# A change to a kernel

A Trainium2 kernel in Tile for eight cores. Each change is traced through the code before it is run; then its result is given, and at the end why.

## The inputs

From the reference program:

~~~python
kernel_name = 'mk_decoder_postln_d1_seqx_r8_54f964'
~~~

The reference program's inputs, by name, type and shape, before any split over the cores:

~~~text
x: bfloat16 [8, 128, 512]
ctx_4096: bfloat16 [8, 128, 512]
L0_attn_w_qkv: bfloat16 [512, 6144]
L0_attn_w_o: bfloat16 [4096, 512]
L0_xattn_Wq: bfloat16 [512, 4096]
L0_xattn_Wk: bfloat16 [512, 1024]
L0_xattn_Wv: bfloat16 [512, 1024]
L0_xattn_Wo: bfloat16 [4096, 512]
L0_xattn_q_norm_w: bfloat16 [128]
L0_xattn_k_norm_w: bfloat16 [128]
L0_ffn_w1q: bfloat16 [1376, 128]
L0_ffn_a1: bfloat16 [2, 512]
L0_ffn_b1: bfloat16 [1376, 2]
L0_ffn_w3q: bfloat16 [1376, 128]
L0_ffn_a3: bfloat16 [2, 512]
L0_ffn_b3: bfloat16 [1376, 2]
L0_ffn_w2q: bfloat16 [512, 344]
L0_ffn_a2: bfloat16 [2, 1376]
L0_ffn_b2: bfloat16 [512, 2]
~~~

## The kernel

This version passes the check below. Parts that the changes do not touch are left out, as marked.

~~~python
# ... lines 1 to 6 stand in the diff
AX = mybir.AxisListType
BF = mybir.dt.bfloat16
F32 = mybir.dt.float32
ALL = [list(range(8))]
NH, NKV, D, S, H = 32, 8, 128, 128, 512
FR = (128, 128, 88)
CH = 344
HT = 64
# ... lines 15 to 48 stand in the diff
    def __init__(self, cap):
        self.ops, self.cap = [], cap
        self.last, self.readers, self.slot = {}, {}, {}
    def op(self, engs, fn, r=(), w=(), a=()):
        i = len(self.ops)
        deps = set()
        for k in r:
            deps.update(self.last[k])
        for k in w:
            deps.update(self.last.get(k, ()))
            deps.update(self.readers.get(k, ()))
        for k in r:
            self.readers.setdefault(k, []).append(i)
        for k in w:
            self.last[k] = [i]
            self.readers[k] = []
        deps.discard(i)
        self.ops.append((fn, deps, list(a), set(r) | set(w)))
    def run(self):
        where, uses, done = {}, {}, set()
        for _, _, a, _ in self.ops:
            for pool, key in a:
                where[key] = pool
        for _, _, _, touch in self.ops:
            for k in touch:
                if k in where:
                    uses[k] = uses.get(k, 0) + 1
        free = {p: list(range(c)) for p, c in self.cap.items()}
        assert len(ORDER) == len(self.ops)
        for x in ORDER:
            i = int(x[1:])
            fn, deps, a, touch = self.ops[i]
            assert deps <= done
            done.add(i)
            for pool, key in a:
                self.slot[key] = free[pool].pop(0)
            fn(ENGINE[x[0]])
            for k in touch:
                if k in where:
                    uses[k] -= 1
                    if not uses[k]:
                        free[where[k]].append(self.slot[k])
def input_shard_spec():
    m = (("core_a", "core_b"), None, None)
    return {
        "x": m,
        "ctx_4096": m,
        "L0_attn_w_o": ("hbm", None),
        "L0_xattn_Wq": (None, "hbm"),
        "L0_xattn_Wk": (None, "hbm"),
        "L0_xattn_Wv": (None, "hbm"),
        "L0_xattn_Wo": ("hbm", None),
    }
def kernel(tc, ins, outs):
    nc = tc.nc
    V, SC, G, PE, SP = nc.vector, nc.scalar, nc.gpsimd, nc.tensor, nc.sync
    pos = np.arange(S)
    rel = pos[:, None] - pos[None, :]
    dist = np.where(rel >= 0, np.sqrt(np.maximum(rel, 0)), 1e30).astype(np.float32)
    dist2 = np.stack([dist, dist / 16.0]).astype(np.float32)
    slopes = [float(2.0 ** (-(h + 1) / 4.0)) for h in range(16)]
    dist_d = nc.inline_tensor(dist2, name="dist_tab")
    ident_d = nc.inline_tensor(np.eye(128, dtype=np.float32), name="ident_tab")
    with (
        tc.sbuf_pool(name="const", bufs=1) as cp,
        tc.sbuf_pool(name="w", bufs=1) as wp,
        tc.sbuf_pool(name="act", bufs=1) as ap,
        tc.sbuf_pool(name="rot", bufs=2) as rp,
        tc.sbuf_pool(name="small", bufs=4) as sp,
        tc.psum_pool(name="pps", bufs=1) as pps,
        tc.psum_pool(name="pacc", bufs=1) as pacc,
    ):
        rcv = [ap.tile([128, 512], BF, name=f"rcv{i}") for i in range(2)]
        rch = [ap.tile([HT, 512], BF, name=f"rch{i}") for i in range(2)]
        rco = [ap.tile([HT, 512], F32, name=f"rco{i}") for i in range(2)]
        every = [[ap.tile([HT, 8, 256], BF, name=f"every{i}{c}") for c in range(2)] for i in range(2)]
        shared = [t[:] for t in rcv + rch + rco + every[0] + every[1]]
        with tc.collective(replica_groups=ALL, shared_outs=shared, sems=8) as cc:
            body(tc, ins, outs, cc, rcv, rch, rco, every, cp, wp, ap, rp, sp, pps, pacc,
                 dist_d, ident_d, slopes)
def body(tc, ins, outs, cc, rcv, rch, rco, every, cp, wp, ap, rp, sp, pps, pacc,
         dist_d, ident_d, slopes):
    nc = tc.nc
    V, SC, G, PE, SP = nc.vector, nc.scalar, nc.gpsimd, nc.tensor, nc.sync
    SC.preload_act_table_set("natural_log_exp_and_others")
    par = SP.partition_id() % 2
    xb = [ap.tile([128, 512], BF, name=f"xb{b}") for b in range(2)]
    cb = [ap.tile([128, 512], BF, name=f"cb{b}") for b in range(2)]
    SC.dma_start(out=xb[0][:], in_=ins["x"][0])
    ident_f = cp.tile([128, 128], F32, name="ident_f")
    SC.dma_start(out=ident_f[:], in_=ident_d[:])
    dist_s = cp.tile([128, 128], F32, name="dist_s")
    wqkv = ins["L0_attn_w_qkv"].rearrange("(k p) c -> p k c", p=128)
    wod = ins["L0_attn_w_o"].rearrange("(h p) c -> p h c", p=128)
    swkv = [wp.tile([128, 4, 2, 256], BF, name=f"swkv{i}") for i in range(2)]
    swq, swo, xwq, xwo = ([None] * 4 for _ in range(4))
    wk = wp.tile([128, 4, 512], BF, name="wk")
    wv = wp.tile([128, 4, 512], BF, name="wv")
    nw = sp.tile([128, 2], BF, name="nw", bufs=1)
    wqd = ins["L0_xattn_Wq"].rearrange("(k p) c -> p k c", p=128)
    wo2d = ins["L0_xattn_Wo"].rearrange("(h p) c -> p h c", p=128)
    def load_skv(i, j):
        SP.dma_start(out=swkv[i][:, :, j, :], in_=wqkv[:, :, bass.ds(par * 512 + (4096 + 1024 * j + 256 * i), 256)])
    def load_w(dst, g, key, src):
        dst[g] = wp.tile([128, 4, 512], BF, name=f"wt{P.slot[key]}")
        SP.dma_start(out=dst[g][:], in_=src)
    def load_dist():
        SP.dma_start(out=dist_s[:], in_=dist_d.rearrange("t p f -> p t f")[:, bass.ds(par, 1), :])
    def load_nw():
        SP.dma_start(out=nw[:, 0:1], in_=ins["L0_xattn_q_norm_w"].rearrange("(p o) -> p o", o=1))
        SP.dma_start(out=nw[:, 1:2], in_=ins["L0_xattn_k_norm_w"].rearrange("(p o) -> p o", o=1))
    fw = {n: wp.tile([128, 4, 3, 128], BF, name=f"fw{n}") for n in ("1", "3")}
    fbx = wp.tile([128, 2, 1376], BF, name="fbx")
    fw2 = wp.tile([128, 4, CH], BF, name="fw2")
    b2T = wp.tile([2, 512], BF, name="b2T")
    a13 = wp.tile([4, 512], BF, name="a13")
    a2 = wp.tile([2, 1376], BF, name="a2")
    G.memset(fbx[:], 0.0)
    def load_ffn(e):
        V.tensor_scalar(out=fw["1"][:, 0:1, 0, 0:1].rearrange("p a b -> p (a b)"), in0=rcv[0][:, 0:1], scalar1=0.0,
                        scalar2=None, op0=ALU.mult)
        for i, n in enumerate(("1", "3")):
            src = ins[f"L0_ffn_w{n}q"].rearrange("(c h) k -> h c k", c=4)
            for j in range(3):
                SP.dma_start(out=fw[n][0 : FR[j], :, j, :], in_=src[j * 128 : j * 128 + FR[j]])
        SP.dma_start(out=fw2[:], in_=ins["L0_ffn_w2q"].rearrange("(c p) k -> p c k", p=128))
        SP.dma_start(out=a13[0:2, :], in_=ins["L0_ffn_a1"][:, :])
        SP.dma_start(out=a13[2:4, :], in_=ins["L0_ffn_a3"][:, :])
        SP.dma_start(out=a2[:], in_=ins["L0_ffn_a2"][:, :])
        with nc.allow_non_contiguous_dma(reason="transposed low-rank factor"):
            for i, n in enumerate(("1", "3")):
                SP.dma_start(out=fbx[2 * i : 2 * i + 2, i, :], in_=ins[f"L0_ffn_b{n}"].rearrange("h r -> r h"))
            SP.dma_start(out=b2T[:], in_=ins["L0_ffn_b2"].rearrange("d r -> r d"))
    ident = cp.tile([128, 128], BF, name="ident")
    ones = cp.tile([128, 1], BF, name="ones")
    mhalf = cp.tile([128, 4], F32, name="mhalf")
    epst = {v: cp.tile([128, 1], F32, name=f"eps{i}") for i, v in enumerate((1e-5, 128e-6))}
    zt = cp.tile([128, 512], BF, name="zt")
    t13s = [ap.tile([128, HT], BF, name=f"t13{b}") for b in range(2)]
    V.memset(zt[:], 0.0)
    V.tensor_copy(out=ident[:], in_=ident_f[:])
    V.memset(ones[:], 1.0)
    V.memset(mhalf[:], -0.5)
    for v, t in epst.items():
        V.memset(t[:], v)
    for b in range(2):
        G.memset(t13s[b][:], 0.0)
# ... lines 196 to 208 left out
    rot = dict(qT=5, sb=2, P=6, Pn=6, PT=4, oT=4, skv=4, kn=4, ksq=1, kk=3, qsq=3, fe=3, gg=3, g2=3, gf=3)
# ... lines 210 to 212 left out
    for n in ("nm", "sm", "r", "bs", "rq", "rst", "kss", "rk", "st", "mv", "lnr"):
        cap[n] = small
    P = Plan(cap)
    T = {}
    def psum(key, shape, dt=F32):
        T[key] = pps.tile(shape, dt, name=f"ps{P.slot[key]}")
        return T[key]
    def buf(name, key, shape, dt=BF):
        pool = sp if name in ("nm", "sm", "r", "bs", "rq", "rst", "kss", "rk", "st", "mv", "lnr") else (
            rp if name in rot else ap)
        T[key] = pool.tile(shape, dt, name=f"{name}_{P.slot[key]}", bufs=1)
        return T[key]
    def copy(e, out, in_, scale=None):
        if e == "ACT":
            SC.activation(out=out, in_=in_, func=A.Copy, scale=1.0 if scale is None else scale)
        elif scale is None:
            V.tensor_copy(out=out, in_=in_)
        else:
            V.tensor_scalar(out=out, in0=in_, scalar1=scale, scalar2=None, op0=ALU.mult)
    def flat(t):
        return t.rearrange("p a b -> p (a b)")
    EV32 = [("ACT", 0.48), ("DVE", 0.6)]
    EV16 = [("DVE", 0.33), ("ACT", 0.48)]
    def ld(key, dur, dst, src):
        P.op(("DMA", dur), lambda e: SP.dma_start(out=dst, in_=src), r=["lead"], w=[key])
    P.op("DMA", lambda e: None, w=["xb0"])
    P.op("DMA", lambda e: None, r=["xb0"], w=["ident"])
    P.op("DMA", lambda e: None, r=["ident"], w=["lead"])
    for i in range(2):
        for j, n in enumerate("kv"):
            P.op("DMA", lambda e, i=i, j=j: load_skv(i, j), r=["lead"], w=[f"w{n}{i}"])
    for g in range(4):
        for key, dst, src in (
# ... lines 246 to 249 left out
        ):
            P.op("DMA", lambda e, g=g, dst=dst, key=key, src=src: load_w(dst, g, key, src), r=["lead"], w=[key],
                 a=[("wt", key)])
    P.op("DMA", lambda e: load_dist(), r=["lead"], w=["dist"])
    P.op("DMA", lambda e: load_nw(), r=["lead"], w=["nw"])
# ... lines 255 to 260 left out
        pk = "p" + dk
# ... lines 262 to 267 left out
    def kv(b, i, split=False):
        w, key, pk = swkv[i], f"kv{b}{i}", f"pkv{b}{i}"
        def pe_k(e):
            ps = psum(pk, [128, 512])
            for j in range(2):
                for k in range(4):
                    PE.matmul(ps[:, j * 128 : j * 128 + 128], w[:, k, 0, j * 128 : j * 128 + 128],
                              xT[b][:, k * 128 : k * 128 + 128], start=k == 0, stop=k == 3)
        def pe_v(e):
            ps = psum(pk + "v", [128, 256]) if split else T[pk][:, 256:512]
            for k in range(4):
                PE.matmul(ps[:] if split else ps, xT[b][:, k * 128 : k * 128 + 128], w[:, k, 1, :],
                          start=k == 0, stop=k == 3)
        P.op("PE", pe_k, r=[f"xT{b}", f"wk{i}", "warm"], w=[pk], a=[("ps", pk)])
        if split:
            def ev_k(e):
                buf("skv", key, [128, 512])
                copy(e, T[key][:, 0:256], T[pk][:, 0:256])
            P.op("ANY", ev_k, r=[pk], w=[key], a=[("skv", key)])
            P.op("PE", pe_v, r=[f"xT{b}", f"wv{i}"], w=[pk + "v"], a=[("ps", pk + "v")])
            P.op("ANY", lambda e: copy(e, T[key][:, 256:512], T[pk + "v"][:]), r=[pk + "v", key],
                 w=[key + "v"])
        else:
            P.op("PE", pe_v, r=[f"xT{b}", f"wv{i}"], w=[pk])
            def ev(e):
                buf("skv", key, [128, 512])
                copy(e, T[key][:], T[pk][:])
            P.op("ANY", ev, r=[pk], w=[key, key + "v"], a=[("skv", key)])
    def qproj(t):
        b, g = UNITS[t]
        cross = t >= 8
        src = x1T[b] if cross else xT[b]
        pk, key = f"pq{t}", f"qT{t}"
        def pe(hs):
            def f(e):
                w = xwq[g] if cross else swq[g]
                if 0 in hs:
                    psum(pk, [128, 512])
                for h in hs:
                    for k in range(4):
                        PE.matmul(T[pk][:, h * 128 : h * 128 + 128], w[:, k, h * 128 : h * 128 + 128],
                                  src[:, k * 128 : k * 128 + 128], start=k == 0, stop=k == 3)
            return f
        rr = [f"x1T{b}", f"xwq{g}"] if cross else [f"xT{b}", f"wq{g}"]
        P.op("PE", pe((0, 1)), r=rr, w=[pk], a=[("ps", pk)])
        P.op("PE", pe((2, 3)), r=rr, w=[pk])
        def ev(e):
            buf("qT", key, [128, 512])
            copy(e, T[key][:], T[pk][:], None if cross else SCL)
        P.op(EV32, ev, r=[pk], w=[key], a=[("qT", key)])
        if cross:
            def sq(e):
                buf("qsq", f"qsq{t}", [128, 512])
                (G if e == "POOL" else V).tensor_tensor(out=T[f"qsq{t}"][:], in0=T[key][:], in1=T[key][:], op=ALU.mult)
            def ss(e):
                psum(f"pss{t}", [128, 4])
                for h in range(4):
                    PE.matmul(T[f"pss{t}"][:, h : h + 1], T[f"qsq{t}"][:, h * 128 : h * 128 + 128], ones[:],
# ... lines 326 to 332 stand in the diff
            buf("rst", rk, [128, 4], F32)
            V.tensor_scalar(out=T[rk][0:p, 0:n], in0=ap_(), scalar1=eps, scalar2=None, op0=ALU.add)
        def pw(e):
            buf(name, key, [128, n], F32)
            G.tensor_tensor(out=T[key][0:p], in0=T[rk][0:p, 0:n], in1=mhalf[0:p, 0:n], op=ALU.pow)
        def ln(e):
            buf("rst", rk, [128, 4], F32)
            SC.activation(out=T[rk][0:p, 0:n], in_=ap_(), func=A.Ln, bias=epst[eps][0:p])
        def ex(e):
            buf(name, key, [128, n], F32)
# ... lines 343 to 349 stand in the diff
    def scale_rows(e, out, in_, r, hs, n):
        if e == "POOL":
            a, z = hs[0], hs[-1] + 1
            G.tensor_tensor(out=out[:, a:z, :], in0=in_[:, a:z, :],
                            in1=r[:, a:z].unsqueeze(2).broadcast_to([128, z - a, n]), op=ALU.mult)
        else:
            for h in hs:
                V.tensor_scalar(out=out[:, h, :], in0=in_[:, h, :], scalar1=r[:, h : h + 1], scalar2=None, op0=ALU.mult)
    def self_unit(t):
        b, g = UNITS[t]
        qk, kk, i = f"qT{t}", f"kv{b}{g // 2}", g % 2
        sk = f"ps{t}"
        def pe_s(e):
            psum(sk, [128, 512])
            for h in range(4):
                PE.matmul(T[sk][:, h * 128 : h * 128 + 128], T[qk][:, h * 128 : h * 128 + 128],
                          T[kk][:, i * 128 : i * 128 + 128], start=True, stop=True)
        P.op("PE", pe_s, r=[qk, kk], w=[sk], a=[("ps", sk)])
        def biased(e):
            buf("sb", f"sb{t}", [128, 4, 128], F32)
            for h in range(4):
                V.scalar_tensor_tensor(out=T[f"sb{t}"][:, h, :], in0=dist_s[:], scalar=-slopes[4 * g + h],
                                       in1=T[sk][:, h * 128 : h * 128 + 128], op0=ALU.mult, op1=ALU.add)
        def mx(e):
            buf("nm", f"nm{t}", [128, 4], F32)
            V.tensor_reduce(out=T[f"nm{t}"][:], in_=T[f"sb{t}"][:], axis=AX.X, op=ALU.max, negate=True)
        P.op("DVE", biased, r=[sk, "dist"], w=[f"sb{t}"], a=[("sb", f"sb{t}")])
        P.op("DVE", mx, r=[f"sb{t}"], w=[f"nm{t}"], a=[("nm", f"nm{t}")])
        def ex(j):
            def f(e):
                if j == 0:
                    buf("P", f"P{t}", [128, 4, 128])
                    buf("sm", f"sm{t}", [128, 4], F32)
                for h in (2 * j, 2 * j + 1):
                    SC.activation(out=T[f"P{t}"][:, h, :], in_=T[f"sb{t}"][:, h, :], func=A.Exp,
                                  bias=T[f"nm{t}"][:, h : h + 1], accum_out=T[f"sm{t}"][:, h : h + 1])
            return f
        P.op("ACT", ex(0), r=[f"sb{t}", f"nm{t}"], w=[f"P{t}", f"sm{t}"], a=[("P", f"P{t}"), ("sm", f"sm{t}")])
        P.op("ACT", ex(1), r=[f"sb{t}", f"nm{t}"], w=[f"P{t}", f"sm{t}"])
        def rc(e):
            buf("r", f"r{t}", [128, 4], F32)
            buf("Pn", f"Pn{t}", [128, 4, 128])
            V.reciprocal(out=T[f"r{t}"][:], in_=T[f"sm{t}"][:])
        def sc_d(e):
            scale_rows(e, T[f"Pn{t}"], T[f"P{t}"], T[f"r{t}"], (2, 3), 128)
        def sc_p(e):
            scale_rows(e, T[f"Pn{t}"], T[f"P{t}"], T[f"r{t}"], (0, 1), 128)
        P.op("DVE", rc, r=[f"sm{t}"], w=[f"r{t}", f"Pn{t}"],
             a=[("r", f"r{t}"), ("Pn", f"Pn{t}")])
        P.op("ANY", sc_d, r=[f"P{t}", f"r{t}", f"Pn{t}"], w=[f"Pn{t}_d"])
        P.op("ANY", sc_p, r=[f"P{t}", f"r{t}", f"Pn{t}"], w=[f"Pn{t}_p"])
        def pe_t(e):
            psum(f"pt{t}", [128, 512], BF)
            for h in range(4):
                PE.transpose(T[f"pt{t}"][:, h * 128 : h * 128 + 128], T[f"Pn{t}"][:, h, :], ident[:])
        P.op("PE", pe_t, r=[f"Pn{t}", f"Pn{t}_d", f"Pn{t}_p"], w=[f"pt{t}"], a=[("ps", f"pt{t}")])
        def ev_t(e):
            buf("PT", f"PT{t}", [128, 512])
            copy(e, T[f"PT{t}"][:], T[f"pt{t}"][:])
        P.op(EV16, ev_t, r=[f"pt{t}"], w=[f"PT{t}"], a=[("PT", f"PT{t}")])
# ... lines 410 to 421 left out
        P.op(EV32, ev, r=[f"pv{t}"], w=[f"oT{t}"], a=[("oT", f"oT{t}")])
# ... lines 423 to 433 left out
    def cross_unit(t):
        b, g = UNITS[t]
        qk = f"qT{t}"
        for i in range(2):
            sk, a, z = f"ps{t}_{i}", 2 * i, 2 * i + 2
# ... lines 439 to 444 left out
            def mx(e, i=i, sk=sk):
                buf("nm", f"nm{t}_{i}", [128, 2], F32)
                V.tensor_reduce(out=T[f"nm{t}_{i}"][:], in_=T[sk][:], axis=AX.X, op=ALU.max, negate=True)
            P.op("DVE", mx, r=[sk], w=[f"nm{t}_{i}"], a=[("nm", f"nm{t}_{i}")])
            def bs(e, i=i, a=a, z=z):
                buf("bs", f"bs{t}_{i}", [128, 2], F32)
                V.tensor_tensor(out=T[f"bs{t}_{i}"][:], in0=T[f"nm{t}_{i}"][:], in1=T[f"rq{t}"][:, a:z], op=ALU.mult)
            P.op("DVE", bs, r=[f"nm{t}_{i}", f"rq{t}"], w=[f"bs{t}_{i}"], a=[("bs", f"bs{t}_{i}")])
            def ex(e, i=i, a=a, sk=sk):
                buf("P", f"P{t}_{i}", [128, 2, 256])
                buf("sm", f"sm{t}_{i}", [128, 2], F32)
                for j in range(2):
                    SC.activation(out=T[f"P{t}_{i}"][:, j, :], in_=T[sk][:, j, :], func=A.Exp,
                                  bias=T[f"bs{t}_{i}"][:, j : j + 1], scale=T[f"rq{t}"][:, a + j : a + j + 1],
                                  accum_out=T[f"sm{t}_{i}"][:, j : j + 1])
            P.op("ACT", ex, r=[sk, f"bs{t}_{i}", f"rq{t}"], w=[f"P{t}_{i}", f"sm{t}_{i}", f"ex{t}_{i}"],
                 a=[("P", f"P{t}_{i}"), ("sm", f"sm{t}_{i}")])
            def rc(e, i=i):
                buf("r", f"r{t}_{i}", [128, 2], F32)
                V.reciprocal(out=T[f"r{t}_{i}"][:], in_=T[f"sm{t}_{i}"][:])
            P.op("DVE", rc, r=[f"sm{t}_{i}"], w=[f"r{t}_{i}"], a=[("r", f"r{t}_{i}")])
            def sc(e, i=i):
                buf("Pn", f"Pn{t}_{i}", [128, 2, 256])
                scale_rows(e, T[f"Pn{t}_{i}"], T[f"P{t}_{i}"], T[f"r{t}_{i}"], (0, 1), 256)
            P.op("ANY", sc, r=[f"P{t}_{i}", f"r{t}_{i}"], w=[f"Pn{t}_{i}"],
                 a=[("Pn", f"Pn{t}_{i}")])
        def pe_t(e):
            psum(f"pt{t}", [128, 2, 2, 2, 128], BF)
            for i in range(2):
                for kb in range(2):
                    for j in range(2):
                        PE.transpose(T[f"pt{t}"][:, i, kb, j, :], T[f"Pn{t}_{i}"][:, j, kb * 128 : kb * 128 + 128], ident[:])
        P.op("PE", pe_t, r=[f"Pn{t}_0", f"Pn{t}_1"], w=[f"pt{t}"], a=[("ps", f"pt{t}")])
        for i in range(2):
            def ev_t(e, i=i):
                buf("PT", f"PT{t}_{i}", [128, 2, 256])
                copy(e, flat(T[f"PT{t}_{i}"][:]), T[f"pt{t}"][:, i].rearrange("p a b c -> p (a b c)"))
            P.op(EV16, ev_t, r=[f"pt{t}"], w=[f"PT{t}_{i}"], a=[("PT", f"PT{t}_{i}")])
        def pe_pv(e):
            psum(f"pv{t}", [128, 512])
            for i in range(2):
                for kb in range(2):
                    PE.matmul(T[f"pv{t}"][:, i * 256 : i * 256 + 256], vx[b][:, kb, g * 128 : g * 128 + 128],
                              T[f"PT{t}_{i}"][:, kb, :], start=kb == 0, stop=kb == 1)
        P.op("PE", pe_pv, r=[f"PT{t}_0", f"PT{t}_1", f"vx{b}0", f"vx{b}1"], w=[f"pv{t}"], a=[("ps", f"pv{t}")])
        out_unit(t)
    def peers(sends):
        for arm in tc.SwitchCoreId([mybir.EngineType.Pool], n=128):
            p = get_hbm_peer(arm.pa)
            sends(arm.logical % 2, p.peer_pid, p.peer_routing_id, p.peer_dma_mask, arm.pa)
    def allreduce_send(i, src, dst):
        def f(h, pid, rid, mask, pa):
            cc.remote_dma(dst[:], src[:], remote_sem=cc.sems[i], pid=pid, routing_id=rid, dma_engine_mask=mask)
        peers(f)
    def scatter_send(i, src, own, dst, dsto):
        def f(h, pid, rid, mask, pa):
            o = (1 - h) * HT
            cc.remote_dma(dst[:], src[o : o + HT, :], remote_sem=cc.sems[i], pid=pid, routing_id=rid, dma_engine_mask=mask)
            o = h * HT
            cc.remote_dma(dsto[:], own[o : o + HT, :], remote_sem=cc.sems[i], pid=pa.pnc, routing_id=pa.rid,
                          dma_engine_mask=mask)
        peers(f)
    def layernorm(k, zk, zap, p, out, ok, pool):
        def bn(e):
            buf("st", f"st{k}", [128, 6], F32)
            V.bn_stats(out=T[f"st{k}"][0:p], in_=zap())
        def ag(e):
            buf("mv", f"mv{k}", [128, 2], F32)
            V.bn_aggr(out=T[f"mv{k}"][0:p], in_=T[f"st{k}"][0:p])
        P.op("DVE", bn, r=[zk], w=[f"st{k}"], a=[("st", f"st{k}")])
        P.op("DVE", ag, r=[f"st{k}"], w=[f"mv{k}"], a=[("mv", f"mv{k}")])
        rsqrt("lnr", f"lnr{k}", f"mv{k}", lambda: T[f"mv{k}"][0:p, 1:2], 1, 1e-5, p, pool)
        def nout(e):
            V.tensor_scalar(out=out()[:], in0=zap(), scalar1=T[f"mv{k}"][0:p, 0:1], scalar2=T[f"lnr{k}"][0:p],
                            op0=ALU.subtract, op1=ALU.mult)
        if out is not None:
            P.op("DVE", nout, r=[zk, f"mv{k}", f"lnr{k}"], w=[ok])
    def reduce_ln(k):
        b = k % 2
        ak, res, rk = (f"acc0{b}", xb, f"xb{b}") if k < 2 else (f"acc1{b}", x1, f"x1{b}")
# ... lines 525 to 527 left out
        def add(e):
            buf("lnt", f"lnt{k}", [128, 512], F32)
            V.tensor_tensor(out=T[f"lnt{k}"][:], in0=T[ak][:], in1=res[b][:], op=ALU.add)
        P.op("ACT", snd, r=[ak], w=[f"snd{k}"], a=[("snd", f"snd{k}")])
        P.op("DVE", add, r=[ak, rk], w=[f"lnt{k}"], a=[("lnt", f"lnt{k}")])
        if k < 2:
            P.op("POOL", lambda e: allreduce_send(k, T[f"snd{k}"], rcv[b]), r=[f"snd{k}"], w=[f"go{k}"])
            P.op("DMA", lambda e: None, r=[f"go{k}", f"snd{k}"], w=[f"fly{k}"])
            P.op("POOL", lambda e: cc.wait_inc(cc.sems[k], 16, acquire=[rcv[b][:]]), r=[f"fly{k}"],
                 w=[f"rcv{k}"])
            def zadd(e):
                V.tensor_tensor(out=T[f"lnt{k}"][:], in0=T[f"lnt{k}"][:], in1=rcv[b][:], op=ALU.add)
            P.op("DVE", zadd, r=[f"rcv{k}"], w=[f"lnt{k}"])
            layernorm(k, f"lnt{k}", lambda: T[f"lnt{k}"][:], 128, lambda: x1[b], f"x1{b}", False)
        else:
            P.op("POOL", lambda e: scatter_send(k, T[f"snd{k}"], T[f"lnt{k}"], rch[b], rco[b]),
                 r=[f"snd{k}", f"lnt{k}"], w=[f"go{k}"])
            P.op("DMA", lambda e: None, r=[f"go{k}", f"snd{k}", f"lnt{k}"], w=[f"fly{k}"])
            P.op("POOL", lambda e: cc.wait_inc(cc.sems[k], 32, acquire=[rch[b][:], rco[b][:]]),
                 r=[f"fly{k}", f"lnt{k}"], w=[f"rcv{k}"])
            def zadd(e):
                buf("lnz", f"lnz{k}", [HT, 512], F32)
                V.tensor_tensor(out=T[f"lnz{k}"][:], in0=rco[b][:], in1=rch[b][:], op=ALU.add)
            P.op("DVE", zadd, r=[f"rcv{k}"], w=[f"lnz{k}"], a=[("lnz", f"lnz{k}")])
            layernorm(k, f"lnz{k}", lambda: T[f"lnz{k}"][:], HT, lambda: x2[b], f"x2{b}", True)
    def nwts(e):
        V.tensor_tensor(out=wqk[:], in0=nw[:, 0:1], in1=nw[:, 1:2], op=ALU.mult)
        V.tensor_scalar(out=wqk[:], in0=wqk[:], scalar1=float(np.sqrt(128.0)), scalar2=None, op0=ALU.mult)
    def xk(b, t):
# ... lines 557 to 566 left out
        P.op(EV32, ev, r=["pxk" + n], w=["kn" + n], a=[("kn", "kn" + n)])
        def sq(e):
            buf("ksq", "ksq" + n, [128, 4, 128])
            (G if e == "POOL" else V).tensor_tensor(out=T["ksq" + n][:], in0=T["kn" + n][:], in1=T["kn" + n][:], op=ALU.mult)
        def rd(e):
            buf("kss", "kss" + n, [128, 4], F32)
            V.tensor_reduce(out=T["kss" + n][:], in_=T["ksq" + n][:], axis=AX.X, op=ALU.add)
        P.op("ANY", sq, r=["kn" + n], w=["ksq" + n], a=[("ksq", "ksq" + n)])
        P.op("DVE", rd, r=["ksq" + n], w=["kss" + n], a=[("kss", "kss" + n)])
        rsqrt("rk", "rk" + n, "kss" + n, lambda: T["kss" + n][:], 4, 128e-6)
        def kk(e):
            buf("kk", "kk" + n, [128, 4, 128])
            scale_rows(e, T["kk" + n], T["kn" + n], T["rk" + n], (0, 1, 2, 3), 128)
        P.op("ANY", kk, r=["kn" + n, "rk" + n], w=["kk" + n], a=[("kk", "kk" + n)])
# ... lines 581 to 585 left out
        def ev2(e):
            V.tensor_scalar(out=kTx[b][:, :, t * 128 : t * 128 + 128],
                            in0=T["pkt" + n][:].rearrange("p (a b) -> p a b", b=128),
                            scalar1=wqk[:], scalar2=None, op0=ALU.mult)
        P.op("DVE", ev2, r=["pkt" + n, "wqk"], w=[f"kTx{b}{t}"])
# ... lines 591 to 599 left out
    def prep():
        for n in ("1", "3"):
            for j in range(3):
                r, pk = FR[j], f"pw{n}{j}"
# ... lines 604 to 620 left out
            for k in range(4):
                PE.transpose(T["pa13"][:, k, :], a13[:, k * 128 : k * 128 + 128], ident[0:4, 0:4])
        P.op("PE", pa, r=["ffw"], w=["pa13"], a=[("ps", "pa13")])
        P.op("ANY", lambda e: copy(e, a13T[:], T["pa13"][:]), r=["pa13"], w=["a13T"])
        def pa2(e):
            psum("pa2", [128, 4, 3, 2], BF)
            for c in range(4):
                for j in range(3):
                    o = c * CH + j * 128
                    PE.transpose(T["pa2"][0 : FR[j], c, j, :], a2[:, o : o + FR[j]], ident[0:2, 0:2])
        def ea2(e):
            V.tensor_copy(out=a2T[:, :, 0:2, :], in_=T["pa2"][:, :, 0:2, :])
            V.tensor_copy(out=a2T[0:88, :, 2, :], in_=T["pa2"][0:88, :, 2, :])
        P.op("PE", pa2, r=["ffw"], w=["pa2"], a=[("ps", "pa2")])
        P.op("ANY", ea2, r=["pa2"], w=["a2T"])
    def ffn(b):
        def fold(e):
            psum(f"pf{b}", [128, HT])
            for k in range(4):
                PE.matmul(T[f"pf{b}"][:], x2[b][:, k * 128 : k * 128 + 128], ident[0:HT, 0:HT], start=k == 0, stop=k == 3)
        P.op("PE", fold, r=[f"x2{b}"], w=[f"pf{b}"], a=[("ps", f"pf{b}")])
        def exf(e):
            buf("xf", f"xf{b}", [128, HT])
            copy(e, T[f"xf{b}"][:], T[f"pf{b}"][:])
        P.op("ANY", exf, r=[f"pf{b}"], w=[f"xf{b}"], a=[("xf", f"xf{b}")])
        def xt(e):
            psum(f"px2T{b}", [128, 4, HT], BF)
            for k in range(4):
                PE.transpose(T[f"px2T{b}"][:, k, :], x2[b][:, k * 128 : k * 128 + 128], ident[0:HT, 0:HT])
        def ext(e):
            buf("x2T", f"x2T{b}", [128, 4 * HT])
            copy(e, T[f"x2T{b}"][:], flat(T[f"px2T{b}"][:]))
        P.op("PE", xt, r=[f"x2{b}"], w=[f"px2T{b}"], a=[("ps", f"px2T{b}")])
        P.op("ANY", ext, r=[f"px2T{b}"], w=[f"x2T{b}"], a=[("x2T", f"x2T{b}")])
        def pl(e):
            psum(f"pl{b}", [4, HT])
            for k in range(4):
                PE.matmul(T[f"pl{b}"][:], a13T[:, k, :], T[f"x2T{b}"][:, k * HT : k * HT + HT], start=k == 0, stop=k == 3)
        P.op("PE", pl, r=[f"x2T{b}", "a13T"], w=[f"pl{b}"], a=[("ps", f"pl{b}")])
        P.op("DVE", lambda e: V.tensor_scalar(out=t13s[b][0:4, :], in0=T[f"pl{b}"][:], scalar1=0.5, scalar2=None,
                                                      op0=ALU.mult), r=[f"pl{b}"], w=[f"t13{b}"])
        for j in range(3):
            n, pk = FR[j], f"ph{b}{j}"
            def base(e, j=j, n=n, pk=pk):
                psum(pk, [128, 2, 4, HT])
                for i, m in enumerate(("1", "3")):
                    for c in range(4):
                        PE.matmul(T[pk][0:n, i, c, :], fwT[m][:, j, c, 0:n], T[f"xf{b}"][:],
                                  start=i == 0 and c == 0, stop=False)
            def low(e, j=j, n=n, pk=pk):
                for i in range(2):
                    for c in range(4):
                        o = c * CH + j * 128
                        PE.matmul(T[pk][0:n, i, c, :], fbx[:, i, o : o + n], t13s[b][:], start=False,
                                  stop=i == 1 and c == 3)
            P.op("PE", base, r=[f"xf{b}", f"fwT1{j}", f"fwT3{j}"], w=[pk], a=[("ps", pk)])
            P.op("PE", low, r=[f"t13{b}", "ffw"], w=[pk])
# ... lines 678 to 694 stand in the diff
        def y0(e):
            psum(f"py{b}", [HT, 512])
            PE.matmul(T[f"py{b}"][:], ident[0:HT, 0:HT], x2[b][:], start=True, stop=False)
        P.op("PE", y0, r=[f"x2{b}"], w=[f"py{b}"], a=[("ps", f"py{b}")])
        for j in range(3):
            n = FR[j]
            def low2(e, j=j, n=n):
                if j == 0:
                    psum(f"pl2{b}", [2, HT])
                for c in range(4):
                    PE.matmul(T[f"pl2{b}"][:], a2T[0:n, c, j, :], T[f"gg{b}{j}"][0:n, c, :],
                              start=j == 0 and c == 0, stop=j == 2 and c == 3)
            def yy(e, j=j, n=n):
                PE.matmul(T[f"py{b}"][:], T[f"gf{b}{j}"][0:n], w2T[0:n, j, :], start=False, stop=False)
            P.op("PE", low2, r=[f"gg{b}{j}", "a2T"], w=[f"pl2{b}"], a=[("ps", f"pl2{b}")] if j == 0 else [])
            P.op("PE", yy, r=[f"gf{b}{j}", f"w2T{j}"], w=[f"py{b}"])
        def t2(e):
            buf("t2", f"t2{b}", [2, HT])
            V.tensor_scalar(out=T[f"t2{b}"][:], in0=T[f"pl2{b}"][:], scalar1=0.5, scalar2=None, op0=ALU.mult)
        P.op("DVE", t2, r=[f"pl2{b}"], w=[f"t2{b}"], a=[("t2", f"t2{b}")])
        P.op("PE", lambda e: PE.matmul(T[f"py{b}"][:], T[f"t2{b}"][:], b2T[:], start=False, stop=True),
             r=[f"t2{b}", "ffw"], w=[f"py{b}"])
        y = [ap.tile([HT, 256], BF, name=f"y{b}{c}") for c in range(2)]
        k = 4 + b
        layernorm(k, f"py{b}", lambda: T[f"py{b}"][:], HT, None, None, True)
        for c in range(2):
            def nout(e, c=c):
# ... lines 722 to 730 stand in the diff
                SP.dma_start(out=od[b, 0][:, :, c * 256 : c * 256 + 256], in_=ev[:, 0])
# ... lines 732 to 740 stand in the diff
        w = [pps.tile([128, 512], F32, name=f"ps{i + j}") for j in range(2)]
        for j in range(n):
            PE.matmul(w[j % 2][:], zt[:, 0:128], zt[:], start=True, stop=True)
    tr = transpose
    tr(lambda: xb[0], lambda: xT[0], "xb0", "xT0", engs=[("DVE", 0.33)])
    P.op("PE", lambda e: warm(4, 3), r=["pxT0"], w=["warm"])
    kv(0, 0, split=True)
    qproj(0)
    self_unit(0)
    qproj(1)
    self_unit(1)
    tr(lambda: xb[1], lambda: xT[1], "xb1", "xT1")
    kv(1, 0)
    qproj(2)
    self_unit(2)
    kv(0, 1)
    for t in (3, 4):
        qproj(t)
        self_unit(t)
    reduce_ln(0)
    qproj(5)
    self_unit(5)
    kv(1, 1)
    for t in (6, 7):
        qproj(t)
        self_unit(t)
    reduce_ln(1)
    P.op("DVE", nwts, r=["nw"], w=["wqk"])
    P.op("DVE", load_ffn, r=["rcv0", "rcv1"], w=["ffreq"])
    P.op("DMA", lambda e: None, r=["ffreq"], w=["ffw"])
    for b in range(2):
        tr(lambda b=b: cb[b], lambda b=b: cT[b], f"cb{b}", f"cT{b}")
        tr(lambda b=b: x1[b], lambda b=b: x1T[b], f"x1{b}", f"x1T{b}")
        for t in range(2):
            xk(b, t)
            xv(b, t)
        for g in range(4):
# ... lines 778 to 789 stand in the diff
~~~

## The check

Each version is built for the chip and then run in the instruction-level simulator with its race detector on. The run must end, and the outputs must be finite and agree with the reference within bounds. A version can fail by a data race, a semaphore race, a deadlock, NaN or inf, wrong values, a read of memory that it has not written, or a refusal by the build. The simulator fills memory that was never written with NaN and refuses most reads of bytes that still belong to an earlier tile. Tile gives a tile its slot at its first write; tiles of one tag take their slots in the order in which the code first writes them, while other ready work may be reordered; a deadlock over slots is found when the kernel is built.

## Change 1, to the kernel above

~~~diff
--- before.py
+++ after.py
@@ -1,6 +1,7 @@
 import numpy as np
 import concourse.bass as bass
 from concourse import mybir
+from concourse.libnrt import PhysicalAddress, get_dma_mask_from_physical, logical_to_physical_core_id
 from concourse.replica_groups import get_hbm_peer
 A = mybir.ActivationFunctionType
 ALU = mybir.AluOpType
@@ -15,34 +16,34 @@
 SELF = [(0, 0), (0, 1), (1, 0), (0, 2), (0, 3), (1, 1), (1, 2), (1, 3)]
 CROSS = [(0, 0), (0, 1), (0, 2), (0, 3), (1, 0), (1, 1), (1, 2), (1, 3)]
 ORDER = """
-d0 d1 d2 d25 d11 p30 p71 v31 d4 p32 v72 d3 p54 d7 p35 p33 p73 d20 v34 p74 v36 p37 a75 d6 p38 p76 d23 v39 d5
-p77 d15 p40 a78 p55 v41 p79 a56 p93 v42 d28 p57 v80 p94 a43 p96 v81 a44 d19 p97 v95 a82 p158 v45 v46 p161
-a83 v47 d8 v58 p48 a98 p162 v49 p99 v59 d16 p50 a163 p113 v84 a51 v85 g86 p114 v100 a60 p87 p52 d12 a61 v101
-p53 v88 a102 v62 p89 d21 g63 v64 p159 a90 p65 a103 v66 p91 p92 v104 a115 d14 v106 g105 p67 p116 v160 a68
-p107 v117 p69 d27 a108 d26 p109 v118 d17 p164 a110 p70 v165 p350 a119 p209 p111 v166 a120 d29 p112 v210 v121
-a351 p213 g123 v122 a167 d24 d18 p124 a214 p354 v125 a168 v206 d22 v215 p126 v355 p363 a127 v216 p128 v169
-a217 v356 d9 v357 g170 p129 a218 g219 p222 v131 a358 a359 d13 v171 a130 v364 p220 p172 a223 g132 p141 v221
-a173 d133 p142 v360 g134 p361 a143 v135 d10 p174 p144 v136 a175 p178 v137 v145 p179 a138 a139 a180 v140 v146
-p211 p181 v212 a147 v362 p261 v182 p224 a148 v183 p233 a225 v149 v151 g150 a184 v226 p152 v227 a185 p235
-p236 v153 a228 v186 a229 p154 v230 a155 g188 p262 v187 p231 a263 p156 v232 a237 p157 v264 a234 v238 p268
-p265 v269 p239 a266 p274 a267 p248 a240 v275 a241 p242 p189 v270 p176 a190 v276 v243 p191 a271 v244 p177
-v192 a245 p287 v272 v249 p193 g273 p194 v250 a251 v246 p288 v196 g247 p313 a289 p314 v252 a195 v253 p300
-v290 a277 g197 p254 v301 d198 p291 p294 v255 a292 g199 v278 a293 v200 a256 a315 v201 g279 p257 p320 v302
-p326 v207 a258 v202 p259 d208 v327 g316 a203 a204 a303 p260 v205 v321 p352 p317 v353 p280 a318 v304 a319
-p376 v305 a281 p377 v328 v322 a329 v282 p365 v295 v296 a378 v330 p374 a366 g331 v379 a297 g367 p428 v375
-p380 p429 a381 v298 v368 a382 p402 a430 p403 v299 a369 a370 p502 v431 a404 g371 p496 p506 v503 a497 p494
-p508 v495 a507 p512 g405 v509 p498 a323 v513 p504 v499 p500 p510 a505 p492 v511 v324 p372 a501 g325 p406
-v373 p432 p283 a433 a434 p435 a407 p415 a493 v436 p389 a408 p383 a284 v437 p306 v390 a308 p285 v391 p286
-v416 a392 v417 p332 v307 v333 p309 a418 v393 v394 p454 a310 v419 p441 v420 a334 p311 v384 a438 p312 v385
-v442 p335 a386 v443 v439 p409 v410 g440 p455 a336 v387 v411 v456 g388 a412 p337 p461 v457 p395 v413 a444
-v462 p458 p338 v396 g414 a459 v445 p467 v397 a460 a339 p398 v463 v340 g446 a464 p421 v468 g341 a399 p447
-v465 d342 v469 g466 v448 a470 p400 v422 p401 v423 g343 a449 v471 p424 v472 a425 p450 v344 p473 a451 v345
-p426 a475 v346 p427 v347 a491 v474 g348 p452 p476 v349 p516 p453 a477 v517 p518 p514 v519 p478 v515 p479
-p520 a480 p526 p527 v481 p521 a528 g482 p532 a522 v529 p533 v523 d483 p538 a534 v530 p539 v524 v525 p541
-g484 v485 p540 v486 v487 v535 v488 p543 v531 g489 v536 v537 p542 v545 p544 v490 p546 p563 v547 p565 p587
-a564 p569 v566 v548 v549 p567 p575 g550 v568 v557 p576 v551 p570 g558 a577 p581 g552 a571 d559 v578 p582
-v572 a583 v573 p588 d553 v579 p590 v574 g560 v580 p589 a561 v584 g554 p591 v585 v586 a555 p592 v594 p593
-d562 p595 v596 d556 v597 v598 g599 v606 v600 g607 d608 g601 d602 g609 a610 g603 a604 d611 d605
+d0 d1 d2 d23 d7 p30 p32 d3 d25 v31 d11 p37 p33 p71 d4 v34 p38 v72 a39 d19 p73 p40 p54 v41 p55 d22 v42 p74
+a56 p57 a43 p113 d15 v58 a44 p114 v59 p178 a115 v45 p76 d6 a60 v47 g46 p77 a61 p48 d5 v78 p161 d24 d26 v62
+a75 p96 v63 g64 d21 p97 v49 p79 a98 v206 p65 p162 v80 d18 a66 p93 v163 p94 v81 p35 d8 a95 p99 a36 p67 a82
+v100 p116 a68 d27 p50 p179 v101 a83 d28 p141 v117 p142 a102 p350 a103 d12 v143 p158 p159 v104 a180 v105 p144
+g106 a160 p209 v145 d9 p164 a351 p107 v118 a51 p181 a108 p354 v146 d29 a119 v210 p109 a120 v84 g86 v85 p213
+d16 a110 v165 p87 a355 p52 v121 v123 a88 g122 p363 v166 a147 d20 p124 a148 v356 p222 v125 a167 d17 v182 p126
+a127 p89 v183 p53 a168 v90 d14 p69 p70 a184 v169 v171 p111 g170 a185 v357 p112 d10 v149 v151 p172 a358 g150
+p128 a359 v186 a214 v173 g187 p129 v188 a364 d13 v215 p174 a130 v216 p152 p189 a175 g132 v153 p91 v190 a217
+p154 d133 a218 v131 a155 p191 g134 p92 g219 v135 a192 p156 v136 a223 p157 p176 v360 p177 v137 a138 a139 p361
+v140 p193 v362 p211 p220 v212 p194 v221 p224 a195 v196 g197 p287 d198 v225 p288 g199 v200 p235 a289 p236
+v201 g226 p233 v207 a237 v227 d208 v290 g238 a228 p261 a229 v202 a203 a204 p313 a234 v205 g230 p314 p352
+a315 p239 v353 p231 a240 p291 v232 a241 p428 a292 v316 a293 p242 p294 p429 v295 p248 p402 a430 v296 v249
+a297 p317 g431 p403 v250 v243 p262 a404 p365 v244 v298 a245 v405 g299 v263 p406 a366 p494 v407 g408 v264
+p510 p326 a251 v246 v511 p432 v327 p376 g367 v433 p454 a318 v252 a319 v253 a495 g434 p274 v328 v368 a329
+p455 v275 p496 p265 g247 p377 a369 v497 a266 p268 a267 v330 p300 v276 a370 a456 v269 g371 p500 a378 v301
+p254 a277 p372 v255 v302 g331 v270 v256 a271 v278 p257 v379 g279 v457 p320 v501 a303 v272 p506 v507 g273
+p508 v509 a258 p380 v304 p502 v381 v305 g382 p280 a503 v321 p306 a282 v322 p458 p498 a323 v307 p259 v281
+v459 p283 v373 g460 a499 p415 v324 p441 a284 v416 p461 g325 p467 a308 v417 p409 v468 a418 p309 v469 p260
+v462 a470 p285 v410 p286 v411 v419 v442 a310 p435 g420 p389 v436 a412 p311 v437 p312 v471 v390 a438 p332
+v391 g472 v463 v443 v413 p383 v334 a392 g414 v384 p492 v385 v493 a386 p421 v393 v394 p374 v423 a464 v387
+v333 g388 v439 p335 v375 a422 v440 p395 a336 v465 p424 v466 a444 v397 p473 v425 p337 a396 v474 p338 a491
+v475 v445 p398 v446 p476 v340 a399 p447 a477 p400 a339 v449 p401 v448 g341 p450 d342 p426 a451 g343 p427
+v344 p452 v345 p453 v346 p478 v347 g348 p479 v349 p512 a480 p541 v481 p516 p514 a517 p504 v515 v505 p518
+g482 p527 v519 d483 p534 v513 p535 g484 v485 p520 a536 p521 v486 p528 a522 v487 a529 v488 a564 v523 g489
+v524 v490 p542 v525 v526 p567 p565 v537 a568 p543 v538 a566 p569 v539 p577 v570 p578 v540 v530 p583 v531
+a579 p584 v532 v533 p544 v580 a585 p571 v581 p572 v582 v586 p546 a573 v587 p545 v548 p547 v574 p549 v575
+p590 v576 v550 p592 p594 p589 v551 p591 v596 v588 p593 v552 g553 p595 p597 v554 v598 g555 d556 v599 v600
+v559 g601 a557 g560 v602 d561 v607 g603 d558 g608 a562 d609 d604 a610 a605 d563 d611 d606
 """.split()
 ENGINE = {"p": "PE", "a": "ACT", "v": "DVE", "g": "POOL", "d": "DMA"}
 class Plan:
@@ -326,7 +327,7 @@
                               start=True, stop=True)
             P.op("ANY", sq, r=[key], w=[f"qsq{t}"], a=[("qsq", f"qsq{t}")])
             P.op("PE", ss, r=[f"qsq{t}"], w=[f"pss{t}"], a=[("ps", f"pss{t}")])
-            rsqrt("rq", f"rq{t}", f"pss{t}", lambda: T[f"pss{t}"][:], 4, 128e-6)
+            rsqrt("rq", f"rq{t}", f"pss{t}", lambda: T[f"pss{t}"][:], 4, 128e-6, pool=t >= 12)
     def rsqrt(name, key, src, ap_, n, eps, p=128, pool=False):
         rk = "t" + key
         def add(e):
@@ -343,7 +344,7 @@
             SC.activation(out=T[key][0:p], in_=T[rk][0:p, 0:n], func=A.Exp, scale=-0.5)
         if pool:
             P.op("DVE", add, r=[src], w=[rk], a=[("rst", rk)])
-            P.op("POOL", pw, r=[rk], w=[key], a=[(name, key)])
+            P.op(("POOL", 0.52 if n == 1 else 1.0), pw, r=[rk], w=[key], a=[(name, key)])
         else:
             P.op("ACT", ln, r=[src], w=[rk], a=[("rst", rk)])
             P.op("ACT", ex, r=[rk], w=[key], a=[(name, key)])
@@ -678,17 +679,26 @@
             ek, gk, g2k, fk = f"fe{b}{j}", f"gg{b}{j}", f"g2{b}{j}", f"gf{b}{j}"
             def th(e, n=n, pk=pk, ek=ek):
                 buf("fe", ek, [128, 4, HT], F32)
-                SC.activation(out=T[ek][0:n], in_=T[pk][0:n, 0], func=A.Silu)
+                if b == 0:
+                    SC.activation(out=T[ek][0:n], in_=T[pk][0:n, 0], func=A.Tanh, scale=0.5)
+                else:
+                    SC.activation(out=T[ek][0:n], in_=T[pk][0:n, 0], func=A.Silu)
+            def m1(e, n=n, pk=pk, ek=ek):
+                V.scalar_tensor_tensor(out=T[ek][0:n], in0=T[ek][0:n], scalar=1.0, in1=T[pk][0:n, 0],
+                                       op0=ALU.add, op1=ALU.mult)
             def m2(e, n=n, pk=pk, ek=ek, gk=gk):
                 buf("gg", gk, [128, 4, HT])
-                V.tensor_tensor(out=T[gk][0:n], in0=T[ek][0:n], in1=T[pk][0:n, 1], op=ALU.mult)
+                V.scalar_tensor_tensor(out=T[gk][0:n], in0=T[ek][0:n], scalar=0.5 if b == 0 else 1.0,
+                                       in1=T[pk][0:n, 1], op0=ALU.mult, op1=ALU.mult)
             def a1(e, n=n, gk=gk, g2k=g2k):
                 buf("g2", g2k, [128, 2, HT])
                 V.tensor_tensor(out=T[g2k][0:n], in0=T[gk][0:n, 0:2, :], in1=T[gk][0:n, 2:4, :], op=ALU.add)
             def a2_(e, n=n, g2k=g2k, fk=fk):
                 buf("gf", fk, [128, HT])
                 V.tensor_tensor(out=T[fk][0:n], in0=T[g2k][0:n, 0, :], in1=T[g2k][0:n, 1, :], op=ALU.add)
-            P.op("ACT", th, r=[pk, "silu"], w=[ek], a=[("fe", ek)])
+            P.op("ACT", th, r=[pk, "tanh" if b == 0 else "silu"], w=[ek, f"act{ek}"], a=[("fe", ek)])
+            if b == 0:
+                P.op("DVE", m1, r=[pk], w=[ek])
             P.op("DVE", m2, r=[pk, ek], w=[gk], a=[("gg", gk)])
             P.op("DVE", a1, r=[gk], w=[g2k], a=[("g2", g2k)])
             P.op("DVE", a2_, r=[g2k], w=[fk], a=[("gf", fk)])
@@ -722,9 +732,16 @@
                 V.tensor_scalar(out=y[c][:], in0=T[f"py{b}"][:, c * 256 : c * 256 + 256], scalar1=T[f"mv{k}"][0:HT, 0:1],
                                 scalar2=T[f"lnr{k}"][0:HT], op0=ALU.subtract, op1=ALU.mult)
             n = f"{b}{c}"
-            def gather(e, c=c, n=n):
-                T["inc" + n] = cc.remote_dma_broadcast_einops(every[b][c][:], y[c][:], remote_sem=cc.sems[4 + 2 * b + c],
-                                                              repeat="R p f -> S p R f")
+            def gather(e, c=c):
+                sem = cc.sems[4 + 2 * b + c]
+                for arm in tc.SwitchCoreId([mybir.EngineType.Pool], n=128):
+                    r = arm.logical % 8
+                    chip = [PhysicalAddress.from_phys(logical_to_physical_core_id(arm.logical - r + i)) for i in range(8)]
+                    masks = [get_dma_mask_from_physical(a.phys, chip[0].phys) for a in chip]
+                    cc.remote_dma(every[b][c][:, r, :], y[c][:], remote_sem=sem, pid=chip[0].pnc,
+                                  routing_id=chip[0].rid, dma_engine_mask=masks[r])
+                    if r == 0:
+                        cc.wait_inc(sem, sum(bin(m).count("1") for m in masks), acquire=[every[b][c][:]])
             def store(e, c=c):
                 od = outs[0].rearrange("(i b) (h p) f -> b h p i f", b=2, h=2)
                 ev = every[b][c][:].rearrange("p (i h) f -> p h i f", h=2)
@@ -732,9 +749,7 @@
                 SC.dma_start(out=od[b, 1][:, :, c * 256 : c * 256 + 256], in_=ev[:, 1])
             P.op("DVE", nout, r=[f"py{b}", f"mv{k}", f"lnr{k}"], w=["y" + n])
             P.op("POOL", gather, r=["y" + n], w=["ga" + n])
-            P.op("DMA", lambda e: None, r=["ga" + n], w=["gf" + n])
-            P.op("POOL", lambda e, c=c, n=n: cc.wait_inc(cc.sems[4 + 2 * b + c], T["inc" + n], acquire=[every[b][c][:]]),
-                 r=["gf" + n], w=["out" + n])
+            P.op("DMA", lambda e: None, r=["ga" + n], w=["out" + n])
             P.op("ACT", store, r=["out" + n], w=["sq" + n])
             P.op("DMA", lambda e: None, r=["sq" + n], w=["st" + n])
     def warm(i, n):
@@ -778,12 +793,15 @@
             qproj(8 + 4 * b + g)
             cross_unit(8 + 4 * b + g)
         reduce_ln(2 + b)
-    P.op("ACT", lambda e: SC.preload_act_table_set("silu_and_others"),
-         r=[f"ex{t}_{i}" for t in range(8, 16) for i in range(2)], w=["silu"])
+    P.op("ACT", lambda e: SC.preload_act_table_set("exp_and_others"),
+         r=[f"lnr{k}" for k in range(2)] + [f"rk{b}{t}" for b in range(2) for t in range(2)]
+         + [f"rq{t}" for t in range(8, 12)], w=["tanh"])
     prep()
     ffn(0)
+    P.op("ACT", lambda e: SC.preload_act_table_set("silu_and_others"),
+         r=[f"ex{t}_{i}" for t in range(8, 16) for i in range(2)] + [f"actfe0{j}" for j in range(3)], w=["silu"])
     ffn(1)
-    warm(0, 4)
+    warm(0, 6)
     E = mybir.EngineType
     with tc.manual_schedule(engines={E.PE, E.Activation, E.DVE, E.Pool, E.SP}):
         P.run()
~~~

### Trace

1. The diff, in its order:
   - Import of physical-address helpers.
   - `ORDER` replaced: the issue order on all queues.
   - `rsqrt` for cross queries gets `pool=t >= 12`: tags `rst`, `rq`.
   - The Pool `pw` op gets a duration tuple.
   - FFN: `Tanh` plus new `m1` for b == 0, `Silu` kept for b == 1; `m2` becomes a `scalar_tensor_tensor`; new key `act{ek}`.
   - `gather`: broadcast replaced by a per-core `remote_dma` into core 0's `every[b][c]`, semaphores 4 to 7; the wait moves inside, for `r == 0` only.
   - The separate wait op is removed.
   - Table preloads: `exp_and_others` added, `silu_and_others` moved after `ffn(0)`.
   - `warm(0, 6)` replaces `warm(0, 4)`.

2. Does `assert len(ORDER) == len(self.ops)` still hold? Both orders reach number 611. The gather block loses one op for each of four (b, c), which is minus 4. `m1` adds three, for j = 0, 1, 2 of b == 0. The tanh preload adds one. The net is 0, so the total stays 612.

3. Do letters match ops? Counting back from `d611`, `ffn(1)` ends with `v602 g603 d604 a605 d606` and `v607 g608 d609 a610 d611`: nout, gather, flight, store, landed, twice. Before them stand `v598 v599 v600 g601`: bn, ag, add, pw. `ffn(0)` ends `v554 g555 d556 a557 d558` and `v559 g560 d561 a562 d563`, then `a564`, the silu preload. The FFN triples read `p520 p521 a522 v523 v524 v525 v526`, which holds exactly one more DVE op than before. `reduce_ln(3)` is `a480 v481 g482 d483 g484 v485 v486 v487 v488 g489 v490`, and `a491` is the tanh preload. The letters agree.

4. `pool=t >= 12`. Unit 12 is `p376 p377 a378 v379 p380 v381 g382`: add on DVE reading PSUM, pow on Pool. Unit 13 is 402 to 408, with `v407 g408`. Is the Pool operand legal? `in0=T[rk][0:p, 0:n]` and `mhalf[0:p, 0:n]` are both SBUF tiles, with n = 4 inside `[128, 4]`. `add` writes `T[rk]` first, and only that DVE op touches PSUM. This respects the PSUM page of the Trainium skill, which says GpSimd cannot access PSUM. Closed.

5. Activation tables. Can an `Ln` run after `exp_and_others` is loaded? The preload reads `lnr0`, `lnr1`, the four `rk` keys and `rq8` to `rq11`. Units 12 to 15 and `lnr2` to `lnr5` use the Pool path, so no `Ln` is left behind `a491`. Softmax `Exp` after it stays legal, since the ScalarE page of the Trainium skill lists exp and tanh in `exp_and_others`. The silu load `a564` depends on every `ex{t}_{i}` and on `actfe00`, `actfe01`, `actfe02`. The new write `act{ek}` with ek = `fe00` spells `actfe00`, so each name has a writer. In the order, `a522`, `a536` and `a529` precede `a564`, and `a566` follows it.

6. FFN arithmetic. For b == 0, `th` gives tanh(0.5h). `m1` gives (tanh + 1)·h, and `m2` gives 0.5·that·g. As silu(h) = 0.5h(1 + tanh(h/2)), the product equals silu(h)·g. For b == 1, `m2` multiplies by 1.0, as before. Each DVE op has one PSUM input (`T[pk]`) and one SBUF input (`T[ek]`). `m1` overwrites `T[ek]` in place at the same addresses, with `fe` in F32. `m1` is ordered after `th` through `w=[ek]`, and `m2` reads `ek`. The slot of `fe` counts `m1` as a touch, so it is not freed early. Values match.

7. Gather. Every core issues `cc.remote_dma(every[b][c][:, r, :], y[c][:], ...)` to `chip[0]`. For r = 0 the slice is index 0, for r = 3 index 3, for r = 7 index 7. Each slice is `[64, 256]` BF, equal to `y`. The eight writes are disjoint and fill all of `[64, 8, 256]` on core 0.

8. Semaphore. (b, c) = (0,0), (0,1), (1,0), (1,1) use `sems[4]` to `sems[7]`, one use each, so rounds cannot mix. Core 0 waits for the sum of popcounts over all eight masks, and each sender passes its own `masks[r]`. If every mask holds 16 bits, the wait is 8 · 16 = 128. The allreduce waits 16 for one send, which is consistent with a full mask for the HBM peer; it says nothing of the other cores' masks. The helper's returned mask is not printed, so an increment per set bit is what the visible code relies on. The wait covers all eight senders, core 0's own send included, so no partial sum passes.

9. Can this hang? Core 0 stops its Pool queue at `g555` until all others send `y00`. The others wait for nothing from core 0 after the scatter exchange `g482`/`g484`, which stands earlier. Their own `g555` has no wait. Core 0's send precedes its wait. No cycle.

10. Does the store on core 0 follow the arrival? The acquire of `every[b][c][:]` sits in the arm, and the store reads that tile afterwards. The ACT DMA depends on the Pool switch block. Ordered.

11. Cores 1 to 7. `store` is not in an arm: every core copies `every[b][c]` to its `outs[0]`. On these cores nothing now fills the tile, so they copy bytes of a declared shared tile that no send reached. Does a judged output depend on them? Core 0 writes the full `outs[0]`: i over four, h over two, both column halves. Which cores' copies are compared is not shown; no output spec is printed. The unfilled bytes pass only through a plain DMA into those cores' own output, and no arithmetic reads them. This stays open: if all eight copies count, NaN appears.

12. `warm(0, 6)` writes `ps0` and `ps1` with reads only of `zt`, which is set at the start. That adds two matmuls per call and nothing new.

13. Weighing. Op count, tables, FFN algebra, Pool operands and core 0's semaphore sum all close. The riskiest access is the read of `every` in `store`. On core 0 the line `cc.wait_inc(sem, sum(...), acquire=[every[b][c][:]])` closes it. On the other seven cores only the unseen choice of the compared output decides. As core 0 holds the complete result, the forecast leans to a pass, with NaN from the unfilled tiles as the main alternative.

Verdict before the run: it passes the check (chance of passing: 57 in 100).

### Result

The version read memory that it had not written, or went out of bounds.

~~~text
concourse.bass_interp.WorkerFailure: Worker process crashed during simulation: 2 (exit code 1)
Worker 2 raised RuntimeError: Attempt to read data for sbuf tensor every00_121 (id: 12) accessed memory that's uninitialized
~~~

## Trying a fix

Step 11 found this fault. The message's worker 2 reads `every00_121`, the tile `every[0][0]`, in `store`; all sends target `chip[0]`, leaving that copy unwritten. Sending every slice to all eight cores supplies it; guarding the store would leave seven outputs unwritten.

~~~diff
--- before.py
+++ after.py
@@ -738,9 +738,9 @@
                     r = arm.logical % 8
                     chip = [PhysicalAddress.from_phys(logical_to_physical_core_id(arm.logical - r + i)) for i in range(8)]
-                    masks = [get_dma_mask_from_physical(a.phys, chip[0].phys) for a in chip]
-                    cc.remote_dma(every[b][c][:, r, :], y[c][:], remote_sem=sem, pid=chip[0].pnc,
-                                  routing_id=chip[0].rid, dma_engine_mask=masks[r])
-                    if r == 0:
-                        cc.wait_inc(sem, sum(bin(m).count("1") for m in masks), acquire=[every[b][c][:]])
+                    for q in chip:
+                        cc.remote_dma(every[b][c][:, r, :], y[c][:], remote_sem=sem, pid=q.pnc, routing_id=q.rid,
+                                      dma_engine_mask=get_dma_mask_from_physical(chip[r].phys, q.phys))
+                    masks = [get_dma_mask_from_physical(a.phys, chip[r].phys) for a in chip]
+                    cc.wait_inc(sem, sum(bin(m).count("1") for m in masks), acquire=[every[b][c][:]])
             def store(e, c=c):
                 od = outs[0].rearrange("(i b) (h p) f -> b h p i f", b=2, h=2)
~~~

Each core now receives eight disjoint slices of `[64, 256]`, and its announced count sums the same masks that its senders pass. `store` waits for that count on every core, so all eight outputs are complete. The operation count stays 612. The risk is 64 sends per round over core pairs whose masks the helper had not yet supplied, and a fault in other changed parts that the crash hid. Chance of passing: 72 in 100.

The patched version passed the check.

The pass confirms that the sends to all eight cores with a wait announced on each, the only lines patched, close the fault; the patched version was not run on a chip. It cures the fault. It gives up the single destination: per (b, c), 64 sends replace 8, and all eight cores keep a full result. That the other seven outputs are compared is not shown. The same lines serve all four tiles, so no other place needs mending.

## Why change 1 failed

The check's own rule decides the case: no read of memory that the version has not written, and the source of a DMA is a read. Before the change, `remote_dma_broadcast_einops` pushed into every core's tile, which protected the same `store` lines.

A chip would likely copy stale bytes into the seven other outputs, with core 0's result unaffected (not run on a chip).

The trace in hindsight. Step 11 reached the place but weighed it wrongly: "The unfilled bytes pass only through a plain DMA into those cores' own output, and no arithmetic reads them." It let the case turn on which cores' outputs are compared. The check fails such a read by itself, before any comparison. Step 13 then left it to an unseen choice and, like step 11, expected NaN as the alternative, where the check refuses the read itself.

Step 9 says "Core 0 stops its Pool queue at `g555`". `cc.wait_inc` by default executes nothing and holds no engine; core 0's later access to `every[b][c]` waits. Its finding of no cycle stands. Step 10 looked only at core 0. On the other seven cores the join pads the count up to core 0's, so their `store` was not held back and had no data to wait for.

To carry over. When a broadcast to all cores becomes sends to one core, check every reader of the destination tile that still runs on the other cores: an unconditional copy-out of bytes that no send and no earlier write reaches fails this check, whether or not its output is compared.
